# A change to a kernel

A Trainium2 kernel in raw Bass. Each change is traced through the code before it is run; then its result is given, and at the end why.

## The inputs

From the reference program:

~~~python
kernel_name = 'mk_gnn_preln_d2_gnn_r8_5fbe4b'
~~~

The reference program's inputs, by name, type and shape:

~~~text
x: float32 [1250, 512]
src: int32 [40000]
dst: int32 [40000]
edge_attr_512: float32 [40000, 512]
L0_gnn_Wm: float32 [512, 512]
L0_gnn_bm: float32 [512]
L0_gnn_Wu: float32 [512, 1024]
L0_gnn_bu: float32 [512]
L0_gnn_gamma: float32 [512]
L0_gnn_beta: float32 [512]
L1_gnn_W1: float32 [512, 1024]
L1_gnn_b1: float32 [1024]
L1_gnn_W2: float32 [1024, 512]
L1_gnn_b2: float32 [512]
L1_gnn_eps: float32 [1]
~~~

## The kernel

This version passes the check below. Parts that the changes do not touch are left out, as marked.

~~~python
from contextlib import ExitStack
import concourse.bass as bass
from concourse import mybir
F32 = mybir.dt.float32
F32R = mybir.dt.float32r
BF16 = mybir.dt.bfloat16
I32 = mybir.dt.int32
U16 = mybir.dt.uint16
ALU = mybir.AluOpType
ACT = mybir.ActivationFunctionType
AX = mybir.AxisListType
P = 128
SUB = 4
SLOTS = 4
HOTS = 2
W = 12
WS = 24
QUAD = 32
EPS = 1e-5
COUNT_MAX = 4096
PREP_OFFS = 12
PREP_KEYS = 19
PREP_ALL = 21
def gnn_kernel(nc, x, src, dst, edge, Wm, bm, Wu, bu, gamma, beta, W1, b1, W2, b2, eps, out):
    N, D = x.shape
    E = edge.shape[0]
    HID = W1.shape[1]
    NT = -(-N // P)
    NP = NT * P
    TAIL = N - (NT - 1) * P
    FC = D // P
    KC = HID // P
    GE = SUB * P
    NG = -(-E // GE)
    ETAIL = E - (NG - 1) * GE
    GP = NG + 1
    HB = NT
    KW = HB * W
    AW = NP + W
    SWD = NP + QUAD
    QS = [(0, 512), (512, 512), (1024, 256)]
    NQ = len(QS)
    ORDER = list(range(4)) + list(range(8, NT)) + list(range(4, 8))
    EARLY = len(ORDER) - 4
    PAUSE = 2
    SLOT = [b if b < EARLY else b + PAUSE for b in range(NT)]
    H1_AT = [4, 5, 7, 9]
    WU_ORDER = list(range(FC, 2 * FC)) + list(range(FC))
    assert ETAIL % 2 == 0 and ETAIL <= GE // 2 and D == GE and FC == 4 and sum(n for _, n in QS) == NP
    assert len(QS) == 3 and QS[2][1] * 2 == 512
    at = [-(-nc.sbuf_base // 64) * 64]
    def place(name, shape, dt, offset=None):
        size = mybir.dt.size(dt)
        for n in shape[1:]:
            size *= n
        if offset is None:
            offset = at[0]
            at[0] += -(-size // 32) * 32
        return nc.alloc_sbuf_tensor_at(name, shape, dt, offset=offset), offset
    X, x_at = place("X", [P, NT, D], F32)
    Hl, _ = place("Hl", [P, NT, D], F32R, x_at)
    Hh, hh_at = place("Hh", [P, NT, D], F32R)
    NW1 = NT - FC
    Wu1T, _ = place("Wu1T", [P, FC, D], F32, hh_at + NW1 * D * 4)
    U, u_at = place("U", [P, NT, D], F32)
    A16, a16_at = place("A16", [P, HB, AW], U16)
    aggT, agg_at = place("aggT", [P, FC, SWD], F32)
    CT, _ = place("CT", [P, FC, D], F32)
    W1s, _ = place("W1s", [P, FC, HID], F32)
# ... lines 70 to 76 left out
    late_temps_at = at[0]
    assert late_temps_at + 7 * GE * 4 <= stream_at + NT * NP * 4 + 3 * D * 4
    at[0] = max(at[0], stream_at + NT * NP * 4 + 3 * D * 4)
    genD, _ = place("genD", [P, SUB, P], F32, stream_at + SUB * D * 4)
    WuN, _ = place("WuN", [P, FC, 2 * D], F32, agg_at)
    Wu2T, _ = place("Wu2T", [P, FC, D], F32, hh_at)
    WmN, _ = place("WmN", [P, FC, D], F32, u_at)
    bmB, _ = place("bmB", [P, FC, P], F32, u_at + 8192)
    AR, _ = place("AR", [P, NT, NP], F32R, stream_at)
    AF, _ = place("AF", [P, NT, NP], F32, stream_at)
    hid, _ = place("hid", [P, KC, NP], F32, stream_at)
    fold, _ = place("fold", [P, HB // 2, NP], U16, stream_at + 7 * NP * 4)
    spare = stream_at + NT * NP * 4
    gammaB, _ = place("gammaB", [P, D], F32, spare)
    betaB, _ = place("betaB", [P, D], F32, spare + 2048)
    b2B, _ = place("b2B", [P, D], F32, spare + 4096)
    W2s, _ = place("W2s", [P, KC, D], F32, a16_at)
    g_tmp = {}
    g_names = ["dst_f", "bigE", "bigA", "valid", "srel", "wrel", "dE", "dA", "hi_f", "lo_f", "key", "tmp"]
    g_places = [u_at + 10240 + n * GE * 4 for n in range(5)] + [hh_at + 8192 + n * GE * 4 for n in range(2)]
    g_places += [late_temps_at + n * GE * 4 for n in range(5)]
    assert len(g_places) == len(g_names) and u_at + 10240 + 5 * GE * 4 <= u_at + NT * D * 4
    for name, where in zip(g_names, g_places):
        g_tmp[name], _ = place("g_" + name, [P, GE], F32, where)
    dst_f, bigE, bigA, valid, srel, wrel, dE, dA, hi_f, lo_f, key, tmpf = g_tmp.values()
    dst_i, _ = place("dst_i", [P, GE], I32, late_temps_at + 5 * GE * 4)
    src_i, _ = place("src_i", [P, GE], I32, late_temps_at + 6 * GE * 4)
    hi_i, _ = place("hi_i", [P, GE], I32, a16_at)
    lo_i, _ = place("lo_i", [P, GE], I32, a16_at + GE * 4)
    ZL = -(-2 * GE * 4 // (AW * 2))
    idx_at = -(-at[0] // 32) * 32
    idxT = {n: place("T_" + n, [P, SUB, GP], F32)[0] for n in ("srel", "key", "lo", "dE", "dA", "hi")}
    iotaF, _ = place("iotaF", [P, P], F32)
    iotaB, _ = place("iotaB", [P, P], BF16)
    ident, _ = place("ident", [P, P], F32)
    pid, _ = place("pid", [P, 1], F32)
    onesF, _ = place("onesF", [P, 1], F32)
    mhalf, _ = place("mhalf", [P, NT], F32)
    buB, buB_at = place("buB", [P, D], F32)
    cbB, _ = place("cbB", [P, D], F32)
    bmC, _ = place("bmC", [P, FC], F32)
    b1C, _ = place("b1C", [P, KC], F32)
    epsC, _ = place("epsC", [P, 1], F32)
    eps1, _ = place("eps1", [P, 1], F32)
    m4, _ = place("m4", [P, 8], F32)
    offs, _ = place("offs", [P, 8], U16)
    offrow, _ = place("offrow", [1, (NG + 1) * 8], U16)
    most, _ = place("most", [P, 1], F32)
    most1_f, _ = place("most1_f", [1, 1], F32)
    most1, _ = place("most1", [1, 1], I32)
    nunc_f, _ = place("nunc_f", [1, 2], F32)
    nunc, _ = place("nunc", [1, 2], I32)
    stats, _ = place("stats", [P, NT, 6], F32)
    mv, _ = place("mv", [P, NT, 2], F32)
    stats2, _ = place("stats2", [P, NT, 6], F32, buB_at)
    mv2, _ = place("mv2", [P, NT, 2], F32)
    ve, _ = place("ve", [P, NT], F32)
    ve2, _ = place("ve2", [P, NT], F32)
    rs, _ = place("rs", [P, NT], F32)
    rs2, _ = place("rs2", [P, NT], F32)
    nb, _ = place("nb", [P, NT], F32)
    degs, _ = place("degs", [P, NT], F32)
    rdeg, _ = place("rdeg", [P, NT], F32)
    has, _ = place("has", [P, NT], F32)
    TB = 3
    Dsum, _ = place("Dsum", [P, NP], F32, idx_at)
    tt = [place(f"tt{i}", [P, D], F32, idx_at + i * 2048)[0] for i in range(TB)]
    h0t = [place(f"h0t{i}", [P, D], F32, a16_at + 20480 + i * 2048)[0] for i in range(2)] + [place("h0t2", [P, D], F32)[0]]
    xt = [place(f"xt{i}", [P, D], F32, a16_at + 16384 + i * 2048)[0] for i in range(2)] + [place("xt2", [P, D], F32)[0]]
    assert a16_at + 20480 + 4096 <= a16_at + HB * AW * 2
    assert at[0] <= nc.sbuf_usable_end, at[0] - nc.sbuf_usable_end
    ctx = ExitStack()
    with ctx:
        ps = ctx.enter_context(nc.psum_tensor("ps", [P, 8, 512], F32))
        def sem(name):
            return ctx.enter_context(nc.semaphore(name))
# ... lines 153 to 161 left out
        ident_ready = sem("ident_ready")
        offs_in = sem("offs_in")
        a_zero = sem("a_zero")
        idxT_mm = sem("idxT_mm")
# ... lines 166 to 250 left out
        block = ctx.enter_context(nc.Block())
        edge_g = edge[0:(NG - 1) * GE, :].rearrange("(g h p j) d -> g p h j d", h=2, p=P, j=2)
        edge_tail = edge[(NG - 1) * GE:E, :].rearrange("(p j) d -> p j d", j=2)
        TP = ETAIL // 2
        VE_AT = NT + 1
        NB_AT = VE_AT + 2
        H0_AT = [15, 15, 16, 17, 18, 19, 20, 21, 22, 23]
        T_AT = [17, 18] + [5 * b + 12 for b in range(2, NT)]
        U_AT = [5 * b + 21 for b in range(NT)]
        HH_AT = [T_AT[b] + 2 for b in range(NW1)] + [U_AT[NT - 1] + 2 + b for b in range(FC)]
        ASIDE = [("product", k) for k in range(FC + 1)] + [("indices", q) for q in range(3, 6)]
        ASIDE = dict(enumerate(ASIDE)) | {T_AT[b]: ("transpose", b) for b in range(NT)} | {U_AT[b]: ("u1", b) for b in range(NT)}
        ASIDE_ORDER = [ASIDE[n] for n in sorted(ASIDE)]
        ASIDE_BANK = {what: 6 + n % 2 for n, what in enumerate(ASIDE_ORDER)}
        assert len(ASIDE) == FC + 4 + 2 * NT and HH_AT[-1] < NG and U_AT[-1] + 1 < NG
        @block.sync
        def _(sp):
            sp.wait_ge(pads_set, 2)
            for t, a in ((dst_i, dst), (src_i, src)):
                sp.dma_start(t[0:NG - 1, :], a[0:(NG - 1) * GE].rearrange("(g e) -> g e", e=GE)).then_inc(idx_in, 16)
                sp.dma_start(t[NG - 1:NG, 0:ETAIL], a[(NG - 1) * GE:E].rearrange("(g e) -> g e", g=1)).then_inc(idx_in, 16)
            sp.dma_start(WuN[:, :, 0:D], Wu[:, 0:D].rearrange("(o p) i -> p o i", p=P)).then_inc(wu1_in, 16)
            sp.dma_start(WmN[:], Wm.rearrange("(m p) i -> p m i", p=P)).then_inc(wm_in, 16)
            sp.wait_ge(pads_set, 3)
            sp.dma_start(X[:, 0:NT - 1, :], x[0:(NT - 1) * P, :].rearrange("(b p) d -> p b d", p=P)).then_inc(x_in, 16)
            sp.dma_start(X[0:TAIL, NT - 1, :], x[(NT - 1) * P:N, :]).then_inc(x_in, 16)
            sp.dma_start(buB[:], bu.rearrange("(a d) -> a d", a=1).broadcast_to([P, D])).then_inc(small_in, 16)
            sp.dma_start(bmC[:], bm.rearrange("(m p) -> p m", p=P), allow_slow_non_contiguous=True).then_inc(small_in, 16)
            sp.dma_start(b1C[:], b1.rearrange("(k p) -> p k", p=P), allow_slow_non_contiguous=True).then_inc(small_in, 16)
            sp.dma_start(epsC[:], eps.rearrange("(a d) -> a d", a=1).broadcast_to([P, 1])).then_inc(small_in, 16)
            for n in range(NG):
                if n >= SLOTS:
                    sp.wait_ge(sums_done, n - SLOTS + 1)
                if n < NG - 1:
                    sp.dma_start(ea[n % SLOTS][:].rearrange("p (h j) d -> p h j d", h=2), edge_g[n]).then_inc(ea_in[n % SLOTS], 16)
                else:
                    sp.dma_start(ea[n % SLOTS][0:TP, 0:2, :], edge_tail).then_inc(ea_in[n % SLOTS], 16)
            sp.dma_start(W1s[:], W1.rearrange("(f p) h -> p f h", p=P)).then_inc(w1_in, 16)
            sp.wait_ge(add_step, NG * SUB)
            sp.wait_ge(sum_step, NG * 2)
            sp.wait_ge(prep, PREP_ALL)
            uncovered = sp.value_load(nunc[0:1, 0:1], min_val=0, max_val=2 * E)
            with sp.If(uncovered > 0):
                with sp.Fori(0, NT) as b:
# ... lines 295 to 302 left out
            for t, a in ((gammaB, gamma), (betaB, beta), (b2B, b2)):
                sp.dma_start(t[:], a.rearrange("(a d) -> a d", a=1).broadcast_to([P, D])).then_inc(late_in, 16)
            def load_x(b):
                if b >= TB:
                    sp.wait_ge(x1_ready, b - TB + 1)
                elif b == 0:
                    sp.wait_ge(conv, NT)
                    sp.wait_ge(fold_step, 1)
                    sp.wait_ge(conv_exact, 1)
                t = ORDER[b]
                rows = P if t < NT - 1 else TAIL
                sp.dma_start(xt[b % TB][0:rows, :], x[t * P:t * P + rows, :]).then_inc(xt_in[b % TB], 16)
            for b in range(TB):
# ... lines 316 to 319 left out
            for b in range(NT):
                rows = P if b < NT - 1 else TAIL
                sp.wait_ge(y_done, b + 1)
                sp.dma_start(out[b * P:b * P + rows, :], U[0:rows, b, :]).then_inc(stored, 16)
            sp.wait_ge(stored, 16 * NT)
        @block.gpsimd
        def _(pool):
            nc.gpsimd.memset(dst_i[:], NP - 1).then_inc(pads_set, 1)
            nc.gpsimd.memset(src_i[:], 0).then_inc(pads_set, 1)
            nc.gpsimd.memset(X[:, NT - 1, :], 0.0).then_inc(pads_set, 1)
# ... lines 330 to 333 left out
            nc.gpsimd.memset(onesF[:], 1.0).then_inc(consts, 1)
            nc.gpsimd.memset(offs[:], 0).then_inc(consts, 1)
            pool.wait_ge(small_in, 64)
            nc.gpsimd.tensor_copy(bmB[:], bmC[:].rearrange("p (m a) -> p m a", a=1).broadcast_to([P, FC, P])).then_inc(bmB_done, 1)
            G = slice(0, NG)
            pool.wait_ge(prep, PREP_KEYS)
            nc.gpsimd.tensor_scalar(valid[G, :], dst_f[G, :], 1.0, None, ALU.add).then_inc(outside_ready, 1)
            pool.wait_ge(outside_ready, 1)
            nc.gpsimd.tensor_tensor(bigE[G, :], valid[G, :], bigE[G, :], ALU.mult).then_inc(outside_ready, 1)
            nc.gpsimd.tensor_tensor(bigA[G, :], valid[G, :], bigA[G, :], ALU.mult).then_inc(outside_ready, 1)
            pool.wait_ge(outside_ready, 3)
            nc.gpsimd.tensor_scalar(dE[G, :], bigE[G, :], 1.0, None, ALU.subtract).then_inc(outside_ready, 1)
            nc.gpsimd.tensor_scalar(dA[G, :], bigA[G, :], 1.0, None, ALU.subtract).then_inc(outside_ready, 1)
            pool.wait_ge(consts, 4)
            pool.wait_ge(ve_ready, 1)
            nc.gpsimd.tensor_tensor(rs[:], ve[:], mhalf[:], ALU.pow).then_inc(rs_ready, 1)
            with pool.Fori(0, NT) as b:
                pool.wait_ge(hi0_ready, b + 1)
                pool.wait_ge(hT_mm, b + 1)
                nc.gpsimd.tensor_tensor(Hl[:, bass.ds(b, 1), :], X[:, bass.ds(b, 1), :], Hh[:, bass.ds(b, 1), :].bitcast(F32),
                                        ALU.subtract).then_inc(low0_ready, 1)
            pool.wait_ge(low0_ready, NT)
            def ahead(b):
                pool.wait_ge(xt_in[b % TB], 16 * (b // TB + 1))
                nc.gpsimd.tensor_tensor(xt[b % TB][:], xt[b % TB][:], betaB[:], ALU.add).then_inc(xb_ready, 1)
                nc.gpsimd.tensor_tensor(h0t[b % TB][:], Hh[:, ORDER[b], :].bitcast(F32), Hl[:, ORDER[b], :].bitcast(F32), ALU.add).then_inc(h0t_ready, 1)
# ... lines 360 to 373 left out
            pool.wait_ge(h1_ready, NT)
            pool.wait_ge(split1, NT)
            with pool.Fori(0, NT) as b:
                t = U[:, bass.ds(b, 1), :]
                nc.gpsimd.tensor_tensor(t, t, b2B[:].rearrange("p (a d) -> p a d", a=1), ALU.add).then_inc(res_step, 1)
                pool.wait_ge(res_step, b * 3 + 1)
                nc.gpsimd.tensor_tensor(t, t, Hh[:, bass.ds(b, 1), :].bitcast(F32), ALU.add).then_inc(res_step, 1)
                pool.wait_ge(res_step, b * 3 + 2)
                nc.gpsimd.tensor_tensor(t, t, Hl[:, bass.ds(b, 1), :].bitcast(F32), ALU.add).then_inc(res_step, 1)
        @block.scalar
        def _(act):
            act.dma_start(WuN[:, :, D:], Wu[:, D:].rearrange("(o p) i -> p o i", p=P)).then_inc(wu2_in, 16)
            def wuT(n):
                k = WU_ORDER[n]
                act.wait_ge(wuT_mm, n + 1)
                nc.scalar.copy(Wu1T[:, k, :] if k < FC else Wu2T[:, k - FC, :], ps[:, 6 + n % 2, :]).then_inc(wuT_done, 1)
            def zero(t, shape, ready):
                nc.scalar.activation(t, iotaF[:, 0:1].rearrange("p (a b) -> p a b", a=1).broadcast_to(shape), ACT.Copy, scale=0.0).then_inc(ready, 1)
            act.wait_ge(consts, 1)
            zero(A16[:, ZL:, :].bitcast(F32), [P, HB - ZL, AW // 2], a_zero)
            for n in range(2 * FC):
                wuT(n)
            zero(aggT[:], [P, FC, SWD], a_zero)
            act.wait_ge(prep, PREP_OFFS)
            act.dma_start(offrow[0:1, 0:NG * 8].rearrange("a (g k) -> a g k", k=8)[:, :, 0:SUB], offs[0:NG, 0:SUB]).then_inc(offs_in, 16)
            act.dma_start(offrow[0:1, 8:].rearrange("a (g k) -> a g k", k=8)[:, :, SUB:], offs[0:NG, SUB:8]).then_inc(offs_in, 16)
            act.wait_ge(prep, PREP_KEYS)
            zero(A16[:, 0:ZL, :].bitcast(F32), [P, ZL, AW // 2], a_zero)
            def source_hots(n):
                h = n % HOTS
                if n >= HOTS:
                    act.wait_ge(counts_done, n - HOTS + 1)
                for j in range(SUB):
                    ins = nc.scalar.activation(square[h][:, j, :], iotaF[:], ACT.Square, bias=idxT["lo"][:, j, n:n + 1], scale=-1.0)
                ins.then_inc(square_ready, 1)
                act.wait_ge(square_ready, n + 1)
                nc.scalar.activation(oneS[h][:], square[h][:], ACT.Relu, bias=onesF[:, 0:1], scale=-1.0).then_inc(hotA_ready, 1)
            def packed_copy(n):
                act.wait_ge(sums_done, n + 1)
                if n >= HOTS:
                    act.wait_ge(turned, n - HOTS + 1)
                nc.scalar.copy(packed_sums[n % HOTS][:], ps[:, n % 2, 0:D // 2]).then_inc(packed_out, 1)
            def h0(b):
                nc.scalar.activation(X[:, b, :], X[:, b, :], ACT.Relu, bias=nb[:, b:b + 1], scale=rs[:, b:b + 1]).then_inc(h0_ready, 1)
            def transposed_h0(b):
                act.wait_ge(hT_mm, b + 1)
                nc.scalar.copy(U[:, b, :], ps[:, ASIDE_BANK["transpose", b], :]).then_inc(hT_done, 1)
            def high_h0(b):
                act.wait_ge(h0_ready, b + 1)
                if b >= NW1:
                    act.wait_ge(u1_mm, NT)
                nc.scalar.copy(Hh[:, b, :], X[:, b, :]).then_inc(hi0_ready, 1)
            def product_out(k):
                act.wait_ge(ct_mm, k + 1)
                nc.scalar.copy(CT[:, k, :], ps[:, ASIDE_BANK["product", k], :]).then_inc(ct_done, 1)
            def indices_out(q, name):
                act.wait_ge(idxT_mm, q + 1)
                nc.scalar.copy(idxT[name][:, :, 0:NG], ps[:, ASIDE_BANK["indices", q], 0:SUB * GP].rearrange("p (j g) -> p j g", j=SUB)[:, :, 0:NG]).then_inc(idxT_out, 1)
            act.wait_ge(consts, 5)
            act.wait_ge(idxT_done, 3)
            for n in range(HOTS):
                source_hots(n)
            for n in range(NG):
# ... lines 437 to 439 left out
                if n - 1 in ASIDE:
                    kind, k = ASIDE[n - 1]
                    if kind == "product" and k < FC:
                        product_out(k)
                    elif kind == "indices":
                        indices_out(k, ("hi", "dE", "dA")[k - 3])
                    elif kind == "transpose":
# ... lines 447 to 457 left out
            for b in range(NT):
                if b == 7:
                    act.wait_ge(dsum_ready, 1)
                nc.scalar.copy(AR[:, b, :], A16[:, b, 0:NP]).then_inc(conv, 1)
            act.wait_ge(most_ready, 2)
            large = act.value_load(most1[0:1, 0:1], min_val=0, max_val=E + P)
            act.wait_ge(conv, NT)
            with act.If(large > COUNT_MAX):
                act.wait_ge(spec_mm, 1)
                for c in range(NT):
                    ins = nc.scalar.copy(AF[:, c, :], A16[:, c, 0:NP])
                ins.then_inc(conv_exact, 1)
            with act.Else():
                nc.scalar.sem_inc(conv_exact, 1)
            def gelu(b):
                act.wait_ge(t_ready, b + 1)
                nc.scalar.activation(tt[b % TB][:], tt[b % TB][:], ACT.Gelu).then_inc(g_ready, 1)
            def h1(b):
                t = ORDER[b]
                act.wait_ge(nb2_ready, b + 1)
                act.wait_ge(h0t_ready, b + 1)
                act.wait_ge(ab_mm, b + 1)
                nc.scalar.activation(X[:, t, :], U[:, t, :], ACT.Relu, bias=nb[:, b:b + 1], scale=rs2[:, b:b + 1]).then_inc(h1_ready, 1)
            def h1_high(b):
                act.wait_ge(h1_ready, b + 1)
                nc.scalar.copy(Hh[:, ORDER[b], :], X[:, ORDER[b], :]).then_inc(hi1_ready, 1)
            def h1T(b):
                t = ORDER[b]
                act.wait_ge(h1T_mm, b + 1)
                act.wait_ge(c_mm, b + 1)
                nc.scalar.activation(aggT[:, :, t * P:(t + 1) * P], ps[:, 6 + b % 2, :].rearrange("p (f n) -> p f n", f=FC),
                                     ACT.Copy, scale=eps1[:, 0:1]).then_inc(h1T_done, 1)
# ... lines 490 to 494 left out
            act.wait_ge(rst_mm, 4)
            def hidden(start, cols, n):
                for k in range(KC):
                    act.wait_ge(hid_mm, n * KC + k + 1)
                    nc.scalar.activation(hid[:, k, bass.ds(start, cols)], ps[:, k % 4, 0:cols], ACT.Relu,
                                         bias=b1C[:, k:k + 1]).then_inc(hid_done, 1)
            with act.Fori(0, NQ - 1) as q:
                hidden(q * 512, 512, q)
            hidden(QS[-1][0], N - QS[-1][0], NQ - 1)
        @block.vector
        def _(dve):
            V = nc.vector
            count = [0]
            def step(ins):
                count[0] += 1
                ins.then_inc(prep, 1)
                dve.wait_ge(prep, count[0])
            V.memset(ps[:, 0:2, 0:D // 2], 0.0).then_inc(banks_zero, 1)
            dve.wait_ge(consts, 2)
            V.tensor_scalar(ident[:], iotaF[:], pid[:, 0:1], None, ALU.is_equal).then_inc(ident_ready, 1)
            dve.wait_ge(idx_in, 64)
            G = slice(0, NG)
            def tiles(t, n=SUB):
                return t[G, :].rearrange("g (j p) -> g j p", j=n)
            def least(first, n):
                return m4[G, first:first + n].rearrange("g (j a) -> g j a", a=1).broadcast_to([NG, n, GE // n])
            step(V.tensor_copy(dst_f[G, :], dst_i[G, :]))
            step(V.tensor_reduce(m4[G, 0:SUB], tiles(dst_f), AX.X, ALU.min))
            step(V.tensor_reduce(m4[G, SUB:SUB + 2], m4[G, 0:SUB].rearrange("g (h j) -> g h j", h=2), AX.X, ALU.min))
            dve.wait_ge(consts, 6)
            step(V.tensor_copy(offs[G, 0:SUB + 2], m4[G, 0:SUB + 2]))
            step(V.tensor_tensor(tiles(wrel), tiles(dst_f), least(0, SUB), ALU.subtract))
            step(V.tensor_tensor(tiles(srel, 2), tiles(dst_f, 2), least(SUB, 2), ALU.subtract))
            step(V.tensor_scalar(valid[G, :], dst_f[G, :], float(N), None, ALU.is_lt))
            step(V.scalar_tensor_tensor(bigE[G, :], srel[G, :], float(WS), valid[G, :], ALU.is_ge, ALU.mult))
            step(V.scalar_tensor_tensor(bigA[G, :], wrel[G, :], float(W), valid[G, :], ALU.is_ge, ALU.mult))
            step(V.scalar_tensor_tensor(tmpf[G, :], bigE[G, :], 1.0, bigA[G, :], ALU.mult, ALU.add))
            step(V.tensor_reduce(m4[G, 6:7], tmpf[G, :], AX.X, ALU.add))
            step(V.tensor_copy(offs[G, 6:7], m4[G, 6:7]))
            assert count[0] == PREP_OFFS
            step(V.tensor_scalar(hi_i[G, :], src_i[G, :], 7, None, ALU.logical_shift_right))
            step(V.tensor_scalar(lo_i[G, :], src_i[G, :], P - 1, None, ALU.bitwise_and))
            step(V.tensor_copy(hi_f[G, :], hi_i[G, :]))
            step(V.tensor_copy(lo_f[G, :], lo_i[G, :]))
            step(V.scalar_tensor_tensor(key[G, :], hi_f[G, :], float(W), wrel[G, :], ALU.mult, ALU.add))
            step(V.tensor_scalar(tmpf[G, :], wrel[G, :], float(W), 4096.0, ALU.is_ge, ALU.mult))
            step(V.tensor_tensor(key[G, :], key[G, :], tmpf[G, :], ALU.add))
            assert count[0] == PREP_KEYS
            for q, name in enumerate(("srel", "key", "lo")):
                dve.wait_ge(idxT_mm, q + 1)
                V.tensor_copy(idxT[name][:, :, 0:NG], ps[:, q, 0:SUB * GP].rearrange("p (j g) -> p j g", j=SUB)[:, :, 0:NG]).then_inc(idxT_done, 1)
            def sums_hots(n):
                if n >= HOTS:
                    dve.wait_ge(sums_done, n - HOTS + 1)
                n1 = idxT["srel"][:, :, n:n + 1].broadcast_to([P, SUB, WS])
                V.tensor_tensor(oneD[n % HOTS][:], iotaF[:, 0:WS].rearrange("p (a n) -> p a n", a=1).broadcast_to([P, SUB, WS]), n1,
                                ALU.is_equal).then_inc(hotD_ready, 1)
            def counts_hots(n):
                if n >= HOTS:
                    dve.wait_ge(counts_done, n - HOTS + 1)
                n1 = idxT["key"][:, :, n:n + 1].broadcast_to([P, SUB, KW])
                V.tensor_tensor(oneK[n % HOTS][:], iotaF[:, 0:KW].rearrange("p (a n) -> p a n", a=1).broadcast_to([P, SUB, KW]), n1,
                                ALU.is_equal).then_inc(hotK_ready, 1)
            def offsets(n, first, end):
                _, loaded = nc.values_load_multi_w_load_instructions(
                    offrow[0:1, n * 8 + first:n * 8 + end], engines=(mybir.EngineType.DVE,), min_val=0, max_val=NP - 1,
                    skip_runtime_bounds_check_because="each is the least of indices of nodes")
                return loaded
            def add_counts(n, j, first):
                cols = A16[:, :, bass.ds(first, W)]
                if j == 0:
                    dve.wait_ge(counts_done, n + 1)
                if n > 0 or j > 0:
                    dve.wait_ge(add_step, n * SUB + j)
                V.tensor_tensor(cols, ps[:, 4 + n % 2, j * KW:(j + 1) * KW].rearrange("p (h w) -> p h w", w=W), cols, ALU.add).then_inc(add_step, 1)
            def add_sums_of(n, half, first):
                cols = aggT[:, :, bass.ds(first, WS)]
                if half == 0:
                    dve.wait_ge(turned, n + 1)
                if n > 0 or half > 0:
                    dve.wait_ge(sum_step, n * 2 + half)
                sums = ps[:, 2 + n % 2, 0:D // 2].rearrange("p (f q) -> p f q", f=FC)[:, :, half * QUAD:half * QUAD + WS]
                V.tensor_tensor(cols, sums, cols, ALU.add).then_inc(sum_step, 1)
            def bias_out():
                dve.wait_ge(ct_mm, FC + 1)
                V.tensor_copy(cbB[:], ps[:, ASIDE_BANK["product", FC], :]).then_inc(cb_done, 1)
            def u1(b):
                dve.wait_ge(u1_mm, b + 1)
                V.tensor_tensor(U[:, b, :], ps[:, ASIDE_BANK["u1", b], :], buB[:], ALU.add).then_inc(u1_done, 1)
            dve.wait_ge(idxT_done, 3)
            for n in range(HOTS):
                sums_hots(n)
                counts_hots(n)
            dve.wait_ge(offs_in, 32)
            step(V.tensor_reduce(nunc_f[0:1, 0:1], offrow[0:1, 8:].rearrange("a (g k) -> a k g", k=8)[:, 6, :], AX.X, ALU.add))
            step(V.tensor_copy(nunc[0:1, 0:1], nunc_f[0:1, 0:1]))
            assert count[0] == PREP_ALL
            dve.wait_ge(a_zero, 3)
            dve.wait_ge(x_in, 32)
            dve.wait_ge(small_in, 64)
            for n in range(NG):
                first = offsets(n, 0, SUB + 2 if n > 0 else SUB)
                add_counts(n, 0, first[0])
                if n + HOTS < NG:
                    sums_hots(n + HOTS)
                add_counts(n, 1, first[1])
                if n + HOTS < NG:
                    counts_hots(n + HOTS)
                add_counts(n, 2, first[2])
                if n > 0:
                    add_sums_of(n - 1, 0, first[SUB])
                add_counts(n, 3, first[3])
                if n > 0:
                    add_sums_of(n - 1, 1, first[SUB + 1])
                if n < NT:
                    V.bn_stats(stats[:, n, :], X[:, n, :]).then_inc(ln0, 1)
                elif n == NT:
                    dve.wait_ge(ln0, NT)
                    for b in range(NT):
                        V.bn_aggr(mv[:, b, :], stats[:, b, :]).then_inc(ln0, 1)
                elif n == VE_AT:
                    dve.wait_ge(ln0, 2 * NT)
                    V.tensor_scalar(ve[:], mv[:, :, 1], EPS, None, ALU.add).then_inc(ve_ready, 1)
                elif n == NB_AT:
                    dve.wait_ge(rs_ready, 1)
                    V.scalar_tensor_tensor(nb[:], mv[:, :, 0], -1.0, rs[:], ALU.mult, ALU.mult).then_inc(nb_ready, 1)
                if n - 1 in ASIDE:
                    kind, k = ASIDE[n - 1]
                    if kind == "product" and k == FC:
                        bias_out()
                    elif kind == "u1":
                        u1(k)
            first = offsets(NG, SUB, SUB + 2)
            for half in range(2):
                add_sums_of(NG - 1, half, first[half])
            dve.wait_ge(add_step, NG * SUB)
            dve.wait_ge(sum_step, NG * 2)
            uncovered = dve.value_load(nunc[0:1, 0:1], min_val=0, max_val=2 * E)
            with dve.If(uncovered > 0):
                with dve.Fori(0, NT) as b:
                    with dve.Fori(0, NG) as g:
                        dve.wait_ge(gen_mm, b * NG + g + 1)
                        for j in range(SUB):
                            last = V.tensor_scalar(genD[:, j, :], iotaF[:], idxT["dE"][:, j, bass.ds(g, 1)], None, ALU.is_equal)
                        last.then_inc(gen_hot, 1)
                        dve.wait_ge(gen_mm, b * NG + g + 2)
                        V.tensor_tensor(aggT[:, :, bass.ds(b * P, P)], ps[:, 0, :].rearrange("p (f n) -> p f n", f=FC),
                                        aggT[:, :, bass.ds(b * P, P)], ALU.add).then_inc(gen_add, 1)
                        dve.wait_ge(gen_add, b * NG + g + 1)
                    V.tensor_scalar(idxT["dE"][:, :, 0:NG], idxT["dE"][:, :, 0:NG], float(-P), None, ALU.add).then_inc(gen_step, 1)
                    dve.wait_ge(gen_step, b + 1)
                with dve.Fori(0, NT) as b:
                    with dve.Fori(0, HB) as h:
                        V.tensor_scalar(idxT["key"][:, :, 0:NG], idxT["hi"][:, :, 0:NG], 0.0, None, ALU.is_equal).then_inc(gen_step, 1)
                        with dve.Fori(0, NG) as g:
                            dve.wait_ge(gen_step, b * (2 * HB + 2) + h * 2 + NT + 1)
                            dve.wait_ge(gen_mm, NT * NG + (b * HB + h) * NG + g + 1)
                            for j in range(SUB):
                                V.tensor_scalar(oneS[0][:, j, :], iotaB[:], idxT["lo"][:, j, bass.ds(g, 1)], None, ALU.is_equal)
                                last = V.tensor_scalar(oneS[1][:, j, :], iotaB[:], idxT["dA"][:, j, bass.ds(g, 1)],
                                                       idxT["key"][:, j, bass.ds(g, 1)], ALU.is_equal, ALU.mult)
# ... lines 656 to 659 left out
                            dve.wait_ge(gen_add, NT * NG + (b * HB + h) * NG + g + 1)
                        V.tensor_scalar(idxT["hi"][:, :, 0:NG], idxT["hi"][:, :, 0:NG], -1.0, None, ALU.add).then_inc(gen_step, 1)
                        dve.wait_ge(gen_step, b * (2 * HB + 2) + h * 2 + NT + 2)
                    V.tensor_scalar(idxT["hi"][:, :, 0:NG], idxT["hi"][:, :, 0:NG], float(HB), None, ALU.add).then_inc(gen_step, 1)
                    V.tensor_scalar(idxT["dA"][:, :, 0:NG], idxT["dA"][:, :, 0:NG], float(-P), None, ALU.add).then_inc(gen_step, 1)
                    dve.wait_ge(gen_step, (b + 1) * (2 * HB + 2) + NT)
                V.nop()
            V.nop().then_inc(summed, 1)
            dve.wait_ge(summed, 1)
            f = fold
            V.tensor_tensor(f[:], A16[:, 0:5, 0:NP], A16[:, 5:10, 0:NP], ALU.add).then_inc(fold_step, 1)
            dve.wait_ge(fold_step, 1)
            V.tensor_tensor(f[:, 0:2, :], f[:, 0:2, :], f[:, 2:4, :], ALU.add).then_inc(fold_step, 1)
# ... lines 673 to 676 left out
            dve.wait_ge(dsum_ready, 1)
            V.tensor_reduce(most[:], Dsum[:], AX.X, ALU.max).then_inc(fold_step, 1)
            dve.wait_ge(most_mm, 1)
            V.tensor_reduce(most1_f[0:1, 0:1], ps[0:1, 4, 0:P], AX.X, ALU.max).then_inc(most_ready, 1)
            dve.wait_ge(most_ready, 1)
            V.tensor_copy(most1[0:1, 0:1], most1_f[0:1, 0:1]).then_inc(most_ready, 1)
            dve.wait_ge(deg_mm, 1)
            V.tensor_scalar(degs[:], ps[:, 5, 0:NT], 1.0, None, ALU.max).then_inc(deg_step, 1)
            V.tensor_scalar(has[:], ps[:, 5, 0:NT], 1.0, None, ALU.min).then_inc(deg_step, 1)
            dve.wait_ge(deg_step, 2)
            V.reciprocal(rdeg[:], degs[:]).then_inc(deg_step, 1)
# ... lines 688 to 691 left out
            dve.wait_ge(deg_step, 3 + NT)
            def packed(first):
                return ps[:, first:first + 2, :].rearrange("p k (g n) -> p (k g) n", g=2)
            def add_sums(products, start):
                part = aggT[:, :, start:start + products.shape[-1]]
                return V.tensor_tensor(part, products, part, ALU.add)
            dve.wait_ge(agg_mm, 1)
            add_sums(ps[:, 0:FC, :], 0).then_inc(agg_done, 1)
            dve.wait_ge(agg_mm, 2)
            add_sums(packed(6), QS[2][0]).then_inc(agg_done, 1)
            def update(b):
                dve.wait_ge(c_mm, b + 1)
                V.scalar_tensor_tensor(tt[b % TB][:], ps[:, 4 + b % 2, :], rdeg[:, ORDER[b]:ORDER[b] + 1], U[:, ORDER[b], :], ALU.mult, ALU.add).then_inc(t_ready, 1)
            def add_h0(b):
                dve.wait_ge(g_ready, b + 1)
                dve.wait_ge(h0t_ready, b + 1)
                V.tensor_tensor(tt[b % TB][:], tt[b % TB][:], h0t[b % TB][:], ALU.add).then_inc(o_sum, 1)
            def o_moments(b):
                dve.wait_ge(o_sum, b + 1)
                V.bn_stats(stats[:, b, :], tt[b % TB][:]).then_inc(o_stats, 1)
            def o_moments2(b):
                dve.wait_ge(o_stats, b + 1)
                V.bn_aggr(mv[:, b, :], stats[:, b, :]).then_inc(o_aggr, 1)
            def o_variance(b):
                dve.wait_ge(o_aggr, b + 1)
                V.tensor_scalar(ve[:, b:b + 1], mv[:, b, 1:2], EPS, None, ALU.add).then_inc(ve1_ready, 1)
            def center(b):
                dve.wait_ge(o_aggr, b + 1)
                V.scalar_tensor_tensor(tt[b % TB][:], tt[b % TB][:], mv[:, b, 0:1], gammaB[:], ALU.subtract, ALU.mult).then_inc(centered, 1)
            def add_x(b):
                dve.wait_ge(centered, b + 1)
                dve.wait_ge(rs1_ready, b + 1)
                dve.wait_ge(xb_ready, b + 1)
                V.scalar_tensor_tensor(U[:, ORDER[b], :], tt[b % TB][:], rs[:, b:b + 1], xt[b % TB][:], ALU.mult, ALU.add).then_inc(x1_ready, 1)
            def x1_moments(b):
                dve.wait_ge(x1_ready, b + 1)
                V.bn_stats(stats2[:, b, :], U[:, ORDER[b], :]).then_inc(x1_stats, 1)
            def x1_moments2(b):
                dve.wait_ge(x1_stats, b + 1)
                V.bn_aggr(mv2[:, b, :], stats2[:, b, :]).then_inc(x1_aggr, 1)
            def x1_variance(b):
                dve.wait_ge(x1_aggr, b + 1)
                V.tensor_scalar(ve2[:, b:b + 1], mv2[:, b, 1:2], EPS, None, ALU.add).then_inc(ve2_ready, 1)
            def shift(b):
                dve.wait_ge(rs2_ready, b + 1)
                V.scalar_tensor_tensor(nb[:, b:b + 1], mv2[:, b, 0:1], -1.0, rs2[:, b:b + 1], ALU.mult, ALU.mult).then_inc(nb2_ready, 1)
            def low_h1(b):
                dve.wait_ge(hi1_ready, b + 1)
                dve.wait_ge(h1T_mm, b + 1)
                V.tensor_tensor(Hl[:, ORDER[b], :], X[:, ORDER[b], :], Hh[:, ORDER[b], :].bitcast(F32), ALU.subtract).then_inc(split1, 1)
            dve.wait_ge(late_in, 48)
            STEPS = [(update, 0), (center, 2), (add_h0, 1), (add_x, 2), (o_moments, 1), (shift, 3), (x1_moments, 2), (o_moments2, 1),
                     (x1_moments2, 2), (o_variance, 1), (x1_variance, 2), (low_h1, 4)]
            for k in range(SLOT[-1] + 5):
                if k == SLOT[EARLY] - 1:
                    dve.wait_ge(ab_mm, NT)
                    for first, end in ((0, P), (P, 512)):
                        add_sums(ps[:, 0:FC, first:end], QS[1][0] + first).then_inc(agg_done, 1)
                for work, lag in STEPS:
                    if k - lag in SLOT:
# ... lines 752 to 756 left out
            for b in range(NT):
                dve.wait_ge(y_mm, b + 1)
                dve.wait_ge(res_step, 3 * b + 3)
                rows = P if b < NT - 1 else TAIL
                V.tensor_tensor(U[0:rows, b, :], ps[0:rows, 4 + b % 2, :], U[0:rows, b, :], ALU.add).then_inc(y_done, 1)
        @block.tensor
        def _(pe):
            T = nc.tensor
            pe.wait_ge(ident_ready, 1)
            pe.wait_ge(wu2_in, 16)
            def transpose_wu(n):
                k = WU_ORDER[n]
                for o in range(FC):
                    last = T.transpose(ps[:, 6 + n % 2, o * P:(o + 1) * P], WuN[:, o, k * P:(k + 1) * P], ident[:])
                last.then_inc(wuT_mm, 1)
# ... lines 772 to 778 left out
            def product(k, to):
                if k == FC:
                    pe.wait_ge(bmB_done, 1)
                for m in range(FC):
                    last = T.matmul(ps[:, to, :], WmN[:, m, k * P:(k + 1) * P] if k < FC else bmB[:, m, :], Wu2T[:, m, :],
                                    start=m == 0, stop=m == FC - 1)
                last.then_inc(ct_mm, 1)
            def transpose_indices(q, name, mine, to):
                for j in range(SUB):
                    cols = slice((j // 2) * (GE // 2) + j % 2, (j // 2 + 1) * (GE // 2), 2) if name in ("srel", "dE") else slice(j * P, (j + 1) * P)
                    last = T.transpose(ps[:, to, j * GP:j * GP + NG], mine[0:NG, cols], ident[0:NG, 0:NG])
                last.then_inc(idxT_mm, 1)
            pe.wait_ge(banks_zero, 1)
            pe.wait_ge(prep, PREP_KEYS)
            for q, (name, mine) in enumerate((("srel", srel), ("key", key), ("lo", lo_f))):
                transpose_indices(q, name, mine, q)
            pe.wait_ge(idxT_done, 3)
# ... lines 796 to 809 left out
            def counts(n):
                h = n % HOTS
                pe.wait_ge(hotK_ready, n + 1)
                pe.wait_ge(hotA_ready, n + 1)
                if n >= 2:
                    pe.wait_ge(add_step, (n - 1) * SUB)
                for j in range(SUB):
                    last = T.matmul(ps[:, 4 + n % 2, j * KW:(j + 1) * KW], oneS[h][:, j, :], oneK[h][:, j, :], start=True, stop=True)
                last.then_inc(counts_done, 1)
            def turn(n):
                pe.wait_ge(packed_out, n + 1)
                if n >= 2:
                    pe.wait_ge(sum_step, (n - 1) * 2)
                for c in range(2):
                    last = T.transpose(ps[:, 2 + n % 2, c * P:(c + 1) * P], packed_sums[n % HOTS][:, c * P:(c + 1) * P], ident[:])
                last.then_inc(turned, 1)
            def transpose_h0(b, to):
                pe.wait_ge(h0_ready, b + 1)
                for f in range(FC):
                    last = T.transpose(ps[:, to, f * P:(f + 1) * P], X[:, b, f * P:(f + 1) * P], ident[:])
                last.then_inc(hT_mm, 1)
            def u1(b, to):
                pe.wait_ge(hT_done, b + 1)
                for f in range(FC):
                    last = T.matmul(ps[:, to, :], U[:, b, f * P:(f + 1) * P], Wu1T[:, f, :], start=f == 0, stop=f == FC - 1)
                last.then_inc(u1_mm, 1)
            def bank_free(what):
                kind, k = what
                if kind == "product" and k < FC:
                    pe.wait_ge(ct_done, k + 1)
                elif kind == "product":
                    pe.wait_ge(cb_done, 1)
                elif kind == "indices":
                    pe.wait_ge(idxT_out, k - 2)
                elif kind == "transpose":
                    pe.wait_ge(hT_done, k + 1)
                else:
                    pe.wait_ge(u1_done, k + 1)
            pe.wait_ge(wm_in, 16)
            for n in range(NG):
# ... lines 850 to 853 left out
                if n in ASIDE:
# ... lines 855 to 859 left out
                    if kind == "product":
                        product(k, to)
                    elif kind == "indices":
                        name, mine = (("hi", hi_f), ("dE", dE), ("dA", dA))[k - 3]
                        if name == "dE":
                            pe.wait_ge(outside_ready, 5)
                        transpose_indices(k, name, mine, to)
                    elif kind == "transpose":
                        transpose_h0(k, to)
                    else:
                        u1(k, to)
            turn(NG - 1)
            pe.wait_ge(prep, PREP_ALL)
            uncovered = pe.value_load(nunc[0:1, 0:1], min_val=0, max_val=2 * E)
            with pe.If(uncovered > 0):
                pe.wait_ge(add_step, NG * SUB)
# ... lines 876 to 891 left out
            def bank(chunk, f, lo, hi):
                if chunk in ("A", "AB"):
                    return ps[:, f, lo:hi]
                first = 4 if chunk in ("B", "E") else 6
                return ps[:, first + f // 2, (f % 2) * 256 + lo:(f % 2) * 256 + hi]
            NODES = {"A": QS[0], "AB": QS[1], "D": QS[2], "E": QS[2], "B": (QS[1][0], 256), "C": (QS[1][0] + 256, 256)}
            def times_A(exact, c, chunk, first_c, last_c):
                start, cols = NODES[chunk]
                for f in range(FC):
# ... lines 901 to 903 left out
                    if exact:
                        T.matmul(to, Hh[:, c, rows].bitcast(F32), AF[:, c, start:start + cols], start=start_bank, stop=False)
                        last = T.matmul(to, Hl[:, c, rows].bitcast(F32), AF[:, c, start:start + cols], start=False, stop=stop_bank)
                    else:
                        T.matmul(to, Hh[:, c, rows], AR[:, c, start:start + cols], start=start_bank, stop=False)
                        last = T.matmul(to, Hl[:, c, rows], AR[:, c, start:start + cols], start=False, stop=stop_bank)
                return last
            def transpose_h1(b):
                t = ORDER[b]
                pe.wait_ge(h1_ready, b + 1)
                if b >= 2:
                    pe.wait_ge(h1T_done, b - 1)
                for f in range(FC):
                    last = T.transpose(ps[:, 6 + b % 2, f * P:(f + 1) * P], X[:, t, f * P:(f + 1) * P], ident[:])
                last.then_inc(h1T_mm, 1)
            def map_agg(b):
                if b >= 2:
                    pe.wait_ge(t_ready, b - 1)
                for f in range(FC):
                    last = T.matmul(ps[:, 4 + b % 2, :], aggT[:, f, ORDER[b] * P:(ORDER[b] + 1) * P], CT[:, f, :], start=f == 0, stop=f == FC - 1)
                last.then_inc(c_mm, 1)
            def layers(exact):
                if exact:
# ... lines 927 to 929 left out
                    last.then_inc(agg_mm, 1)
                else:
                    pe.wait_ge(spec_mm, 1)
                    T.sem_inc(agg_mm, 1)
# ... lines 934 to 937 left out
                def enter(b, chunks):
                    pe.wait_ge(split1, b + 1)
                    for chunk in chunks:
                        last = times_A(exact, ORDER[b], chunk, b == 0, b == NT - 1)
                    return last
                pe.wait_ge(agg_done, 1)
                for c in range(NT):
# ... lines 945 to 1001 left out
            def hidden(start, cols, n):
                for k in range(KC):
                    pe.wait_ge(hid_done, n * KC + k + 1)
                    for f in range(FC):
                        last = T.matmul(ps[:, k % 4, 0:cols], W1s[:, f, k * P:(k + 1) * P], aggT[:, f, bass.ds(start, cols)],
                                        start=f == 0, stop=f == FC - 1)
                    last.then_inc(hid_mm, 1)
# ... lines 1009 to 1021 left out
_INS = ['x', 'src', 'dst', 'edge_attr_512', 'L0_gnn_Wm', 'L0_gnn_bm', 'L0_gnn_Wu', 'L0_gnn_bu', 'L0_gnn_gamma',
        'L0_gnn_beta', 'L1_gnn_W1', 'L1_gnn_b1', 'L1_gnn_W2', 'L1_gnn_b2', 'L1_gnn_eps']
_OUTS = [((1250, 512), 'float32')]
def kernel(**inputs):
# ... lines 1026 to 1031 left out
    for name in _INS:
        a = _np.ascontiguousarray(inputs[name])
        arrays[f"in_{name}_dram"] = a
        args.append(nc.dram_tensor(f"in_{name}_dram", a.shape, _mybir.dt.from_np(a.dtype), kind="ExternalInput").ap())
    for i, (shape, dtype) in enumerate(_OUTS):
        dt = _mybir.dt.from_np(_np.dtype(dtype))
        args.append(nc.dram_tensor(f"out_{i}_dram", shape, dt, kind="ExternalOutput").ap())
# ... lines 1039 to 1042 left out
~~~

## The check

Each version is built for the chip and then run in the instruction-level simulator with its race detector on. The run must end, and the outputs must be finite and agree with the reference within bounds. A version can fail by a data race, a semaphore race, a deadlock, NaN or inf, wrong values, a read of memory that it has not written, or a refusal by the build. The simulator fills memory that was never written with NaN and refuses most reads of bytes that still belong to an earlier tile.

## Change 1, to the kernel above

~~~diff
--- before.py
+++ after.py
@@ -120,7 +120,7 @@
     eps1, _ = place("eps1", [P, 1], F32)
     m4, _ = place("m4", [P, 8], F32)
     offs, _ = place("offs", [P, 8], U16)
-    offrow, _ = place("offrow", [1, (NG + 1) * 8], U16)
+    offrow, _ = place("offrow", [1, NG * 8], U16)
     most, _ = place("most", [P, 1], F32)
     most1_f, _ = place("most1_f", [1, 1], F32)
     most1, _ = place("most1", [1, 1], I32)
@@ -395,8 +395,7 @@
                 wuT(n)
             zero(aggT[:], [P, FC, SWD], a_zero)
             act.wait_ge(prep, PREP_OFFS)
-            act.dma_start(offrow[0:1, 0:NG * 8].rearrange("a (g k) -> a g k", k=8)[:, :, 0:SUB], offs[0:NG, 0:SUB]).then_inc(offs_in, 16)
-            act.dma_start(offrow[0:1, 8:].rearrange("a (g k) -> a g k", k=8)[:, :, SUB:], offs[0:NG, SUB:8]).then_inc(offs_in, 16)
+            act.dma_start(offrow[:].rearrange("a (g k) -> a g k", k=8), offs[0:NG, :]).then_inc(offs_in, 16)
             act.wait_ge(prep, PREP_KEYS)
             zero(A16[:, 0:ZL, :].bitcast(F32), [P, ZL, AW // 2], a_zero)
             def source_hots(n):
@@ -516,21 +515,22 @@
             G = slice(0, NG)
             def tiles(t, n=SUB):
                 return t[G, :].rearrange("g (j p) -> g j p", j=n)
-            def least(first, n):
-                return m4[G, first:first + n].rearrange("g (j a) -> g j a", a=1).broadcast_to([NG, n, GE // n])
+            firsts = m4[G, 0:SUB].rearrange("g (h j) -> g h j", h=2)
+            def least(t):
+                return t.broadcast_to([NG, t.shape[1], GE // t.shape[1]])
             step(V.tensor_copy(dst_f[G, :], dst_i[G, :]))
             step(V.tensor_reduce(m4[G, 0:SUB], tiles(dst_f), AX.X, ALU.min))
-            step(V.tensor_reduce(m4[G, SUB:SUB + 2], m4[G, 0:SUB].rearrange("g (h j) -> g h j", h=2), AX.X, ALU.min))
+            step(V.tensor_tensor(firsts[:, :, 0], firsts[:, :, 0], firsts[:, :, 1], ALU.min))
             dve.wait_ge(consts, 6)
-            step(V.tensor_copy(offs[G, 0:SUB + 2], m4[G, 0:SUB + 2]))
-            step(V.tensor_tensor(tiles(wrel), tiles(dst_f), least(0, SUB), ALU.subtract))
-            step(V.tensor_tensor(tiles(srel, 2), tiles(dst_f, 2), least(SUB, 2), ALU.subtract))
+            step(V.tensor_copy(offs[G, 0:SUB], m4[G, 0:SUB]))
+            step(V.tensor_tensor(tiles(wrel), tiles(dst_f), least(m4[G, 0:SUB].rearrange("g (j a) -> g j a", a=1)), ALU.subtract))
+            step(V.tensor_tensor(tiles(srel, 2), tiles(dst_f, 2), least(firsts[:, :, 0:1]), ALU.subtract))
             step(V.tensor_scalar(valid[G, :], dst_f[G, :], float(N), None, ALU.is_lt))
             step(V.scalar_tensor_tensor(bigE[G, :], srel[G, :], float(WS), valid[G, :], ALU.is_ge, ALU.mult))
             step(V.scalar_tensor_tensor(bigA[G, :], wrel[G, :], float(W), valid[G, :], ALU.is_ge, ALU.mult))
             step(V.scalar_tensor_tensor(tmpf[G, :], bigE[G, :], 1.0, bigA[G, :], ALU.mult, ALU.add))
-            step(V.tensor_reduce(m4[G, 6:7], tmpf[G, :], AX.X, ALU.add))
-            step(V.tensor_copy(offs[G, 6:7], m4[G, 6:7]))
+            step(V.tensor_reduce(m4[G, SUB:SUB + 1], tmpf[G, :], AX.X, ALU.add))
+            step(V.tensor_copy(offs[G, SUB:SUB + 1], m4[G, SUB:SUB + 1]))
             assert count[0] == PREP_OFFS
             step(V.tensor_scalar(hi_i[G, :], src_i[G, :], 7, None, ALU.logical_shift_right))
             step(V.tensor_scalar(lo_i[G, :], src_i[G, :], P - 1, None, ALU.bitwise_and))
@@ -555,11 +555,15 @@
                 n1 = idxT["key"][:, :, n:n + 1].broadcast_to([P, SUB, KW])
                 V.tensor_tensor(oneK[n % HOTS][:], iotaF[:, 0:KW].rearrange("p (a n) -> p a n", a=1).broadcast_to([P, SUB, KW]), n1,
                                 ALU.is_equal).then_inc(hotK_ready, 1)
-            def offsets(n, first, end):
+            def offsets(n):
                 _, loaded = nc.values_load_multi_w_load_instructions(
-                    offrow[0:1, n * 8 + first:n * 8 + end], engines=(mybir.EngineType.DVE,), min_val=0, max_val=NP - 1,
-                    skip_runtime_bounds_check_because="each is the least of indices of nodes")
-                return loaded
+                    offrow[0:1, n * 8:n * 8 + SUB].bitcast(I32), engines=(mybir.EngineType.DVE,), min_val=0, max_val=(NP << 16) - 1,
+                    skip_runtime_bounds_check_because="each is a pair of least indices of nodes")
+                firsts = []
+                for pair in loaded:
+                    firsts += [pair & 0xFFFF, pair >> 16]
+                return [nc.s_assert_within(first, 0, NP - 1, skip_runtime_bounds_check_because="each is the least of indices of nodes")
+                        for first in firsts]
             def add_counts(n, j, first):
                 cols = A16[:, :, bass.ds(first, W)]
                 if j == 0:
@@ -585,27 +589,29 @@
             for n in range(HOTS):
                 sums_hots(n)
                 counts_hots(n)
-            dve.wait_ge(offs_in, 32)
-            step(V.tensor_reduce(nunc_f[0:1, 0:1], offrow[0:1, 8:].rearrange("a (g k) -> a k g", k=8)[:, 6, :], AX.X, ALU.add))
+            dve.wait_ge(offs_in, 16)
+            step(V.tensor_reduce(nunc_f[0:1, 0:1], offrow[:].rearrange("a (g k) -> a k g", k=8)[:, SUB, :], AX.X, ALU.add))
             step(V.tensor_copy(nunc[0:1, 0:1], nunc_f[0:1, 0:1]))
             assert count[0] == PREP_ALL
             dve.wait_ge(a_zero, 3)
             dve.wait_ge(x_in, 32)
             dve.wait_ge(small_in, 64)
+            before, first = None, offsets(0)
             for n in range(NG):
-                first = offsets(n, 0, SUB + 2 if n > 0 else SUB)
                 add_counts(n, 0, first[0])
                 if n + HOTS < NG:
                     sums_hots(n + HOTS)
                 add_counts(n, 1, first[1])
                 if n + HOTS < NG:
                     counts_hots(n + HOTS)
+                following = offsets(n + 1) if n + 1 < NG else None
                 add_counts(n, 2, first[2])
                 if n > 0:
-                    add_sums_of(n - 1, 0, first[SUB])
+                    add_sums_of(n - 1, 0, before[0])
                 add_counts(n, 3, first[3])
                 if n > 0:
-                    add_sums_of(n - 1, 1, first[SUB + 1])
+                    add_sums_of(n - 1, 1, before[2])
+                before, first = first, following
                 if n < NT:
                     V.bn_stats(stats[:, n, :], X[:, n, :]).then_inc(ln0, 1)
                 elif n == NT:
@@ -624,9 +630,8 @@
                         bias_out()
                     elif kind == "u1":
                         u1(k)
-            first = offsets(NG, SUB, SUB + 2)
             for half in range(2):
-                add_sums_of(NG - 1, half, first[half])
+                add_sums_of(NG - 1, half, before[2 * half])
             dve.wait_ge(add_step, NG * SUB)
             dve.wait_ge(sum_step, NG * 2)
             uncovered = dve.value_load(nunc[0:1, 0:1], min_val=0, max_val=2 * E)
~~~

### Trace

1. The diff, hunk by hunk.
   - `offrow` shrinks from (NG+1)*8 to NG*8 U16.
   - Scalar queue: two DMAs `offs` -> `offrow` become one of all 8 columns, and `offs_in` now totals 16.
   - Vector prep: the half minima are no longer reduced into m4[4:6]. A `tensor_tensor` min writes m4 columns 0 and 2 in place. `offs` takes columns 0:4, and the uncovered count moves from column 6 to column 4.
   - `offsets` loads two I32 words and splits each with `& 0xFFFF` and `>> 16`.
   - `offs_in` wait 32 -> 16, and the `nunc_f` reduce reads column SUB.
   - The loop carries `before`, `first` and `following`. The sums use before[0] and before[2], and the load that followed the loop is gone.

2. Step counts. Up to PREP_OFFS the steps are copy, reduce, min, copy, wrel, srel, valid, bigE, bigA, tmp, reduce, copy: 12, equal to PREP_OFFS. The next seven give 19, and the two nunc steps give 21. Every waiter on `prep` keeps its meaning.

3. In-place min. `firsts` views m4[G, 0:4] as [NG,2,2]. Inputs are columns {0,2} and {1,3}, and the output is {0,2}. Does a written element get read later by the same instruction at another address? Column 0 is read only as element 0 of in0 and column 2 only as element 1, while the second input covers only 1 and 3. Each output lands on its own input. Both SBUF inputs start at partition 0, so there is no quadrant mismatch. The producing reduce is waited for by `step`, and so is the min before the next reader.

4. Does wrel still agree with the scatter position? Take minima 40, 35, 50, 60. After the min, m4 is 35, 35, 50, 60. Tile 0 gives wrel = dst - 35, `offs` column 0 holds 35, and `add_counts(n, 0, first[0])` adds at column 35. Both sides use the same number. Tiles 1 and 3 keep their own minima. The offset never exceeds the tile's least, so wrel stays nonnegative. If wrel reaches W=12, bigA marks the edge, key gets +4096, and the edge is counted as uncovered and goes to the general path. With sorted dst column 0 is already the smaller and nothing changes at all.

5. Half minima. srel subtracts `firsts[:, :, 0:1]`, [NG,2,1] broadcast to [NG,2,256]: columns 0 and 2, now min(m4[0],m4[1]) and min(m4[2],m4[3]). These are the numbers the old reduce gave. `least(m4[G,0:4]...)` has shape [NG,4,1] to [NG,4,128], matching `tiles(wrel)`.

6. Columns of `offs`. Columns 0:4 and 4 are written by the Vector engine after `consts` >= 6. Columns 5:8 come from the pool memset `offs`, which is before that wait. The DMA waits for prep 12, hence after all three. So no unwritten byte is moved. m4 column 4 is written by the reduce before the copy reads it, and no other printed reader of columns 4:6 remains. The count is at most 2*512 = 1024, exact in U16.

7. The DMA. The destination [1,NG,8] and source [NG,8] both hold NG*8 elements in the same order, with 16-byte rows. Row n lands at n*8..n*8+7. Old rows put half minima and the count one row later, and now all are in row n, so NG*8 elements suffice. One DMA raises `offs_in` by 16, and `dve.wait_ge(offs_in, 16)` requires all of it. Could a partial count satisfy this wait? With two DMAs on one semaphore it could; here the sole printed producer is this DMA, and 16 is its full increment. The Trainium skill's DMA page says that only the full 16 means the data landed.

8. nunc. `offrow[:]` rearranged "a k g" at k=4 has shape [1,NG] with stride 8 and lies inside the buffer: last index (NG-1)*8+4 < NG*8. The sum over all groups is taken, as before. The old form started at element 8 only because of the shift.

9. The load. Elements n*8..n*8+3 are 8 bytes at byte offset 16n from a 32-byte-rounded base, so two aligned 32-bit words. Word 0 holds first[0] in the low half and first[1] in the high half; word 1 holds first[2] and first[3]. The list order is therefore 0,1,2,3. The largest word is 1279*65536 + 1279 = 83,822,623, below (1280<<16)-1 = 83,886,079 and below 2^31, so the sign bit is clear and `>> 16` is harmless. Each half is in 0..1279, as `s_assert_within` states. That narrowing is needed for the slice bounds: 1279+12 = 1291 <= AW = 1292 and 1279+24 = 1303 <= SWD = 1312. The odd column of A16 is 2-byte aligned, enough for U16.

10. Loop trips.
    - n=0: `first` = row 0, and sums are skipped, so `before` = None is untouched. `following` = row 1.
    - n=1: `before` = row 0, and `add_sums_of(0, 0, before[0])` and `(0, 1, before[2])` use group 0's half minima.
    - n=40: `before` = row 39, `first` = row 40, `following` = row 41.
    - n=NG-1: `following` = None, and sums for NG-2 use row NG-2. After rotation `before` = row NG-1, which the final two sums use. `first` = None is not read again there.

    All rows are in range, and the load of row n+1 sits after `offs_in`.

11. Semaphores in the loop: `add_step` still goes up by 4 per group and `sum_step` by 2, with the same waits before each add. Moving a register load between `counts_hots` and `add_counts(n, 2, ...)` adds no wait and removes none, so Tensor's waits on `(n - 1) * SUB` and `(n - 1) * 2` stay reachable.

12. Register lifetime. Could row n-1's values be overwritten while held? At most three rows of two words are live, six words, against six loaded per old iteration. Each call takes new values rather than rewriting a named register in the printed code. How the builder allocates them and lowers `&` and `>>` is not printed. That is a remaining unknown, with no printed fault.

13. Tail group. ETAIL <= 256, so tiles 2 and 3 are all pads at 1279, and m4[2] = 1279. Padding adds to node column 1279 only, beyond N=1250. The `valid` mask keeps pads out of the uncovered count. The general path reads dE, dA and hi, whose formulas are unchanged, and dE and dA take their flags from the new bigE and bigA, so it stays consistent.

14. Weighing. No printed step yields a race, a stuck wait, an unwritten read or a wrong offset. The riskiest new access is the packed load with row carry-over. It closes by `firsts += [pair & 0xFFFF, pair >> 16]` together with `before, first = first, following`, and its data by `dve.wait_ge(offs_in, 16)`. The residual risk is a builder refusal of the expressions or of the register use. The forecast is a pass.

Verdict before the run: it passes the check (chance of passing: 85 in 100).

### Result

The version passed the check. It also gave the right result on a Trainium2 chip.

## Why change 1 passed

A near version read memory that it had not written, or went out of bounds:

~~~text
RuntimeError: Attempt to read data for sbuf tensor offpair_122 (id: 79) accessed memory that's potentially conflicting with
  - offrow_121 (line 59, 
~~~

From that version to this one:

~~~diff
--- before.py
+++ after.py
@@ -121,6 +121,5 @@
     m4, _ = place("m4", [P, 8], F32)
     offs, _ = place("offs", [P, 8], U16)
-    offrow, offrow_at = place("offrow", [1, NG * 8], U16)
-    offpair, _ = place("offpair", [1, NG * 4], I32, offrow_at)
+    offrow, _ = place("offrow", [1, NG * 8], U16)
     most, _ = place("most", [P, 1], F32)
     most1_f, _ = place("most1_f", [1, 1], F32)
@@ -559,5 +558,5 @@
             def offsets(n):
                 _, loaded = nc.values_load_multi_w_load_instructions(
-                    offpair[0:1, n * 4:n * 4 + SUB // 2], engines=(mybir.EngineType.DVE,), min_val=0, max_val=(NP << 16) - 1,
+                    offrow[0:1, n * 8:n * 8 + SUB].bitcast(I32), engines=(mybir.EngineType.DVE,), min_val=0, max_val=(NP << 16) - 1,
                     skip_runtime_bounds_check_because="each is a pair of least indices of nodes")
                 firsts = []
~~~

The riskiest access is the packed load. The DMA writes U16 values through `offrow`, and the loop then wants them as 32-bit pairs. The passing version reads `offrow[0:1, n * 8:n * 8 + SUB].bitcast(I32)`: same tensor, 8 bytes at byte 16n, after `dve.wait_ge(offs_in, 16)`, the full increment of the only printed DMA on that semaphore.

The near version placed a second tensor, `offpair`, at `offrow_at` and loaded from it. Nothing was ever written under that name. Its message names `offpair_122` as read and `offrow_121` as conflicting. The deciding rule comes from that message and the stated check: most reads of bytes that still belong to another tensor are refused when made under a different name, and this load is one of them. A bitcast view stays inside the writer's tensor. The physical bytes are the same in both forms, so the refusal looks like the checker's; that near version has no chip run here.

The values also stay right. The halves split as `pair & 0xFFFF, pair >> 16`, giving tiles 0 to 3 in order. Columns 0 and 2 hold the half minima after the in-place `min`. `wrel` subtracts the same stored numbers that `add_counts` uses as offsets. `before, first = first, following` keeps group n-1's row for its sums.

The trace in hindsight. The forecast was right. Steps 4, 5, 9 and 10 decided it: same minima in keys and offsets, correct halves, correct row carried. Step 7 closed the data's arrival. Step 9 has a false number: "1279*65536 + 1279 = 83,822,623"; the value is 83,821,823, still below 83,886,079, so its conclusion stands. Step 9 checked alignment and order but did not say that the view keeps the writer's name, which is what the near version broke. Step 12's "Each call takes new values" rested on unprinted builder behaviour; the pass settles that the build accepts the expressions and register use, and the chip run gave right results.

To carry over. When a load is widened to take several packed values at once, check that it reads through a bitcast of the tensor that the DMA wrote, not a second tensor placed at the same offset, and that each half feeds the offset its keys were computed from.
